# A change to a kernel

A Trainium2 kernel in raw Bass. Each change is traced through the code before it is run; then its result is given, and at the end why.

## The inputs

From the reference program:

~~~python
kernel_name = 'mk_decoder_preln_d2_seqx_r8_6d664f'
~~~

The reference program's inputs, by name, type and shape:

~~~text
x: float32 [2, 512, 128]
ctx_768: float32 [2, 77, 96]
L0_attn_cons_vec: float32 [16]
L0_attn_Wq: float32 [128, 128]
L0_attn_bq: float32 [128]
L0_attn_Wk: float32 [128, 128]
L0_attn_bk: float32 [128]
L0_attn_Wv: float32 [128, 128]
L0_attn_bv: float32 [128]
L0_attn_cg_W: float32 [128, 16]
L0_attn_cg_b: float32 [16]
L0_attn_am_W: float32 [16, 16]
L0_attn_am_b: float32 [16]
L0_attn_ca_Win: float32 [128, 384]
L0_attn_ca_bin: float32 [384]
L0_attn_ca_Wout: float32 [128, 128]
L0_attn_ca_bout: float32 [128]
L0_attn_mc_Win: float32 [128, 384]
L0_attn_mc_bin: float32 [384]
L0_attn_mc_Wout: float32 [128, 128]
L0_attn_mc_bout: float32 [128]
L0_attn_Wo: float32 [128, 128]
L0_attn_bo: float32 [128]
L0_xattn_Wq: float32 [128, 128]
L0_xattn_bq: float32 [128]
L0_xattn_Wk: float32 [96, 128]
L0_xattn_bk: float32 [128]
L0_xattn_Wv: float32 [96, 128]
L0_xattn_bv: float32 [128]
L0_xattn_Wo: float32 [128, 128]
L0_xattn_bo: float32 [128]
L0_ffn_centroids: float32 [8, 128]
L0_ffn_routing_bias: float32 [8]
L0_ffn_Wfc_r: float32 [8, 512, 128]
L0_ffn_Wproj_r: float32 [8, 128, 512]
L0_ffn_Wfc_sh: float32 [2, 512, 128]
L0_ffn_Wproj_sh: float32 [2, 128, 512]
L1_attn_qkv_w: float32 [384, 128]
L1_attn_qkv_b: float32 [384]
L1_attn_proj_w: float32 [128, 128]
L1_attn_proj_b: float32 [128]
L1_xattn_Wq: float32 [128, 128]
L1_xattn_bq: float32 [128]
L1_xattn_Wk: float32 [96, 128]
L1_xattn_bk: float32 [128]
L1_xattn_Wv: float32 [96, 128]
L1_xattn_bv: float32 [128]
L1_xattn_W1: float32 [128, 256]
L1_xattn_b1: float32 [256]
L1_xattn_W2: float32 [256, 128]
L1_xattn_b2: float32 [128]
L1_ffn_Wg: float32 [16, 128]
L1_ffn_W1: float32 [16, 128, 128]
L1_ffn_W2: float32 [16, 64, 128]
L1_ffn_Ws1: float32 [128, 256]
L1_ffn_Ws2: float32 [128, 128]
~~~

## The kernel

This version passes the check below. Parts that the changes do not touch are left out, as marked.

~~~python
from contextlib import ExitStack
import numpy as np
import concourse.bass as bass
from concourse import mybir
F32 = mybir.dt.float32
BF16 = mybir.dt.bfloat16
F32R = mybir.dt.float32r
ALU = mybir.AluOpType
ACT = mybir.ActivationFunctionType
AX = mybir.AxisListType
P = 128
D = 128
NB, S = 2, 512
NT = NB * S // P
TPB = S // P
HALF = 512
# ... lines 17 to 23 left out
class Sems:
    def __init__(self, nc, ctx):
        self.nc, self.ctx, self.made = nc, ctx, {}
    def __call__(self, name):
        if name not in self.made:
            self.made[name] = self.nc.alloc_semaphore(name=name)
# ... lines 30 to 37 left out
        self.eng, self.sem, self.n = eng, sem, 0
# ... lines 39 to 43 left out
    def __init__(self, K, tag, banks=(0, 1)):
        self.K, self.tag, self.banks = K, tag, banks
# ... lines 46 to 49 left out
        self.xn_ready = K.sem(f"{tag}_xn_ready")
        self.turned = K.sem(f"{tag}_turned")
        self.h_ready = K.sem(f"{tag}_h_ready")
        self.h_by_dve = K.sem(f"{tag}_h_by_dve")
    def table(self, act):
        K, nc = self.K, self.K.nc
        nc.scalar.activation(K.warm[:, :], K.eps[:, :], ACT.Sqrt)
    def stats(self, dve, b):
        K, nc = self.K, self.K.nc
# ... lines 59 to 64 left out
        K, nc = self.K, self.K.nc
# ... lines 66 to 73 left out
        K, nc = self.K, self.K.nc
# ... lines 75 to 81 left out
        K, nc = self.K, self.K.nc
# ... lines 83 to 86 left out
    def evacuate(self, act, b, bank=None):
        K, nc = self.K, self.K.nc
        bank = self.banks[b] if bank is None else bank
# ... lines 90 to 95 left out
    def turn(self, pe, b, bank=None):
        K, nc = self.K, self.K.nc
        bank = self.banks[b] if bank is None else bank
        for i in range(b * TPB, (b + 1) * TPB):
            pe.wait_ge(self.xn_ready, i + 1)
            nc.tensor.transpose(K.ps[:, bank, P * (i % TPB):P * (i % TPB) + P], K.xn[:, i, :],
                                K.ident[:, :]).then_inc(self.turned, 1)
    def tensor(self, pe):
        for b in range(NB):
            self.turn(pe, b)
# ... lines 106 to 112 left out
    def __init__(self, q, k, v, rows, heads, hd, b, key_tiles, q0, k0, out, scale, width, mparts, after=()):
# ... lines 114 to 116 left out
        self.after = after
# ... lines 118 to 140 left out
class PairJob(Job):
    SIDE, STEP, PARTS = 64, 8, 6
# ... lines 143 to 155 left out
class CrossJob(Job):
    stride = CTX_PAD
    STEP, PARTS = 4, 3
# ... lines 159 to 168 left out
    def __init__(self, q, k, v, strip, b, out, scale, mparts, first=0, count=4):
        super().__init__(q, k, v, 32, list(range(4 * strip + first, 4 * strip + first + count)), 8, b, KEY_TILES, b * S,
                         b * S, out, scale, 32, mparts)
        self.strip, self.first = strip, first
# ... lines 173 to 181 left out
class Attention:
    A_SLOTS, B_SLOTS, P_SLOTS = 2, 3, 10
# ... lines 184 to 188 left out
    def __init__(self, K, tag, jobs, lead, lead_blocks, probs, osb, negmax, prologue=(), extras=None, held=(), evacuate_on_vector=False,
                 busy=(0, 0, 7), within=0):
        self.evacuate_on_vector, self.within = evacuate_on_vector, within
        self.K, self.jobs, self.lead, self.lead_blocks = K, jobs, lead, lead_blocks
# ... lines 193 to 223 left out
        extras = extras or {}
# ... lines 225 to 244 left out
        order, jobs = self.order, self.jobs
# ... lines 246 to 258 left out
        for first, end in zip(starts, starts[1:]):
# ... lines 260 to 304 left out
    def mx(self, u):
        G = self.jobs[u].G
# ... lines 307 to 310 left out
        before = self.free_at[step][0]
# ... lines 312 to 324 left out
        K, nc, ps = self.K, self.K.nc, self.K.ps
# ... lines 326 to 392 left out
    def vector(self, dve):
        nc, ps = self.K.nc, self.K.ps
        turned = 0
        for step in self.order:
# ... lines 397 to 429 left out
            elif kind == "T":
# ... lines 431 to 435 left out
                inv = self.K.inv[:, 0:TPB * G].rearrange("p (t j) -> p t j", t=TPB)
# ... lines 437 to 444 left out
    def scalar(self, act):
        nc, ps = self.K.nc, self.K.ps
        for step in self.order:
# ... lines 448 to 452 left out
            if kind == "B":
                kt, _ = job.units[i]
# ... lines 455 to 463 left out
            elif kind == "M":
                slot = u % (self.lead + 1)
# ... lines 466 to 476 left out
    def sync(self, sp):
        for step in self.order:
# ... lines 479 to 485 left out
            slot = u % (self.lead + 1)
# ... lines 487 to 492 left out
class Stacks:
    def __init__(self, K, tag, items, slots, bufs, bank):
        self.K, self.items, self.slots, self.bank = K, items, slots, bank
        self.full, self.rest, self.parts = bufs
        self.projected = K.sem(f"{tag}_projected")
        self.gate_done = K.sem(f"{tag}_gate_done")
        self.f_by_act = K.sem(f"{tag}_f_by_act")
        self.f_by_dve = K.sem(f"{tag}_f_by_dve")
        self.part1_done = K.sem(f"{tag}_part1_done")
        self.rest_done = K.sem(f"{tag}_rest_done")
        self.part2_done = K.sem(f"{tag}_part2_done")
        self.part3_done = K.sem(f"{tag}_part3_done")
        self.v_done = K.sem(f"{tag}_v_done")
        self.cut = [n for n, it in enumerate(items) if it["kind"] in "qk"]
        self.stacked = [K.sem(f"{tag}_stacked{i}") for i in range(len(self.cut))]
    def number(self, n, test):
        return sum(bool(test(it)) for it in self.items[:n + 1])
# ... lines 510 to 512 left out
        it = self.items[n]
# ... lines 514 to 520 left out
    def stacked_when(self, n):
        parts = self.items[n]["parts"]
# ... lines 523 to 525 left out
    def _part(self, n, i):
        it, slot = self.items[n], self._m(n) % self.slots
        parts = self.parts[:, slot, :]
        if it["parts"] == 3:
            parts = parts.bitcast(BF16)
        return parts[:, i * HALF:i * HALF + it["cols"]]
# ... lines 532 to 536 left out
        K, nc, it = self.K, self.K.nc, self.items[n]
        bank = self.bank(n)
# ... lines 539 to 546 left out
    def act_first(self, act, n):
        K, nc, it = self.K, self.K.nc, self.items[n]
        if it["kind"] == "v":
            return
        cols = it["cols"]
        product = K.ps[:, self.bank(n), 0:cols]
        if it["kind"] == "gate":
            act.wait_ge(self.projected, n + 1)
            gates = self.number(n, lambda x: x["kind"] == "gate")
            if gates > 1:
                act.wait_ge(self.f_by_dve, gates - 1)
            nc.scalar.activation(K.gate[:, 0:cols], product, ACT.Sigmoid, bias=it["bias"]).then_inc(self.gate_done, 1)
            return
        full = self.full[:, self._m(n) % self.slots, 0:cols]
        if it.get("gated"):
            act.wait_ge(self.f_by_dve, self.number(n, lambda x: x.get("gated")))
            nc.scalar.copy(self._part(n, 0), full).then_inc(self.part1_done, 1)
# ... lines 564 to 566 left out
        nc.scalar.activation(full, product, ACT.Identity, bias=it["bias"]).then_inc(self.f_by_act, 1)
        nc.scalar.activation(self._part(n, 0), product, ACT.Identity, bias=it["bias"]).then_inc(self.part1_done, 1)
    def act_second(self, act, n):
        nc, it = self.K.nc, self.items[n]
        if it["kind"] in "qk" and it["parts"] == 3:
            act.wait_ge(self.rest_done, self._m(n) + 1)
            nc.scalar.copy(self._part(n, 1), self.rest[:, self._m(n) % self.slots, 0:it["cols"]]) \
                .then_inc(self.part2_done, 1)
    def dve_read(self, dve, n):
        K, nc, it = self.K, self.K.nc, self.items[n]
        bank = self.bank(n)
        if it["kind"] == "v":
            dve.wait_ge(self.projected, n + 1)
            for t, (at, size) in enumerate(it["tiles"]):
                last = nc.vector.tensor_tensor(
                    it["dst"](t, size),
                    K.ps[0:size, bank, t * D:(t + 1) * D].rearrange("p (h d) -> p h d", d=it["hd"]),
                    it["bias"][0:size, :].rearrange("p (h d) -> p h d", d=it["hd"]), ALU.add)
            last.then_inc(self.v_done, 1)
        elif it.get("gated"):
            dve.wait_ge(self.projected, n + 1)
            dve.wait_ge(self.gate_done, self.number(n, lambda x: x["kind"] == "gate"))
            self._slot_free(dve, n)
            cols = it["cols"]
# ... lines 591 to 614 stand in the diff
        it = self.items[n]
        if it.get("step"):
            pairs = PAIRS if it["parts"] == 3 else PASSES
            places = [(pair[it["kind"] == "k"], it["stack"][c::it["step"], :, it["s0"]:it["s0"] + it["cols"]])
                      for c, pair in enumerate(pairs)]
# ... lines 620 to 627 left out
    def load(self, eng, n, first=0, end=None):
        it = self.items[n]
# ... lines 630 to 632 left out
        if it.get("filled"):
            eng.wait_ge(*it["filled"])
        for part, dst in self.loads(n)[first:end]:
            if part == 0:
                eng.wait_ge(self.part1_done, m + 1)
            elif count == 2:
                eng.wait_ge(self.rest_done, m + 1)
            else:
                eng.wait_ge((self.part2_done, self.part3_done)[part - 1], self.threes(n))
# ... lines 642 to 647 left out
def clear_v(ops, chain, v, hd):
    chain(ops.memset(v[:, :, :, :, :].rearrange("p b t h w -> p (b t h w)"), 0.0))
    chain(ops.memset(v[:, :, :, :, hd:hd + 1].rearrange("p b t h w -> p (b t h) w"), 1.0))
PAIR_SIDES, STRIP_SIDES = 2, 4
def interleaved(nc, out, w, moving, sides):
    size = P // sides
    for s in range(sides):
        last = nc.tensor.matmul(out[s * size:(s + 1) * size], w[:, s::sides], moving, start=True, stop=True,
                                skip_group_check=True)
# ... lines 657 to 669 left out
HIGH, LOW = 0, 1
PASSES = [(HIGH, HIGH), (HIGH, LOW), (LOW, HIGH)]
def as_f32(ap):
    return ap.bitcast(F32)
def three_passes(nc, out, weights, moving, start, stop):
    for i, (a, b) in enumerate(PASSES):
        last = nc.tensor.matmul(out, weights(a), moving(b), start=(start and i == 0), stop=(stop and i == 2),
                                skip_group_check=True)
# ... lines 678 to 685 left out
def keep_busy(K, bank, count):
    for _ in range(count):
        K.nc.tensor.matmul(K.ps[:, bank, 3 * P:4 * P], K.squares[:, 0, :], K.squares[:, 1, :], start=True, stop=True,
                           skip_group_check=True)
def turn_tiles(nc, pe, K, src, bank0, ready, sem, first=0, count=NT):
# ... lines 691 to 705 left out
def decoder_kernel(nc, A, out):
    ctx = ExitStack()
    with ctx:
        K = Kernel()
        K.nc = nc
        K.sem = Sems(nc, ctx)
        def sb(name, shape, dt=F32, where=ctx):
            return where.enter_context(nc.sbuf_tensor(name, shape, dt))
        K.ps = ctx.enter_context(nc.psum_tensor("ps", [P, 8, 512], F32))
        K.x_tok = sb("x_tok", [P, NT, D])
        K.h_ft = sb("h_ft", [P, NB * S])
        K.xn = sb("xn", [P, NT, D])
        K.stats = sb("stats", [P, NT, 6])
        K.mv = sb("mv", [P, NT, 2])
        K.std = sb("std", [P, 2, NT])
        K.eps = sb("eps", [P, 1])
        K.warm = sb("warm", [P, 1])
        K.ident = sb("ident", [P, P])
        K.inv = sb("inv", [P, 64])
        K.by_strip = sb("columns_by_strip", [P, len(COLUMNS)])
        K.gate = sb("gate", [P, HALF])
        y_ft = sb("y_ft", [CTX_D, NB * CTX_LEN])
        tok_a = sb("tok_a", [P, NT, D])
        ft_a = sb("ft_a", [P, NB * S])
        W, col, row = {}, {}, {}
# ... lines 731 to 735 left out
        K.squares = squares_sb
# ... lines 737 to 756 left out
        gated_tiles = region.tiles("gated", ([P, NB, 8, S], BF16), ([P, NB, 8, S], BF16), ([P, NB, TPB, 16, 32], F32))
# ... lines 758 to 766 left out
        wide = WideCross(K, sb, W, col, row, y_ft, tok_a, ft_a, h2, wfc, routing_b)
# ... lines 768 to 781 left out
        Q = QuantTiles(K, sb)
        X = CrossTiles(K, sb, W, row, y_ft)
# ... lines 784 to 798 left out
class GatedAttention(Attention):
    lead_growth = 4
    FILL_BANK = 6
    def __init__(self, K, stk, stk_prologue, bufs, jobs, lead, prologue, extras, held, W, col, row, wide):
        self.wide = wide
        self.own_bank = {wide.TURN: 4, wide.Q: 5, wide.SCORES: 7}
        self.stk, self.stk_prologue, self.W, self.col, self.row = stk, stk_prologue, W, col, row
        self.tok_a, self.tok_b, self.ft_a, self.c_ft = bufs[3:]
# ... lines 807 to 821 left out
        kind, u, i = step
        if kind == "P" and u >= self.stk_prologue:
            return self.stk.read_when(u)
        if kind in "CD":
# ... lines 826 to 829 left out
    def read(self, step):
        return self.free_at[step][1]
    def last_turned(self, eng, b, meta):
        u = max(n for n, j in enumerate(self.jobs) if j.b == b and j.meta == meta)
        eng.wait_ge(*self.free_at["T", u, 0][1])
    def extra_tensor(self, pe, step):
        K, nc, ps, bank = self.K, self.K.nc, self.K.ps, self.bank_of.get(step)
        kind, b, i = step
        if kind == "P":
            if b >= self.stk_prologue:
                self.slot_free(pe, step)
            if b == self.stk_prologue:
                pe.wait_ge(*self.late_loaded)
            if b == 7:
                self.ln.wait_half(pe, 1)
# ... lines 845 to 850 stand in the diff
            self.wide.tensor(pe, b, i, self.own_bank.get(i, bank))
        if kind not in "CD":
            return
# ... lines 854 to 860 left out
        elif i == 1:
            pe.wait_ge(*self.read((kind, b, 0)))
# ... lines 863 to 871 left out
    def extra_scalar(self, act, step):
        kind, b, i = step
        if kind == "P":
            self.stk.act_first(act, b)
        elif kind == "Q":
            self.stk.act_second(act, b)
        elif kind == "L":
            self.stk.load(act, b, 3)
        elif kind == "X":
            if i == WideCross.FIRST:
                act.wait_ge(self.experts_loaded, 32)
# ... lines 883 to 889 stand in the diff
            self.load_experts(act, i)
        elif kind in "CD" and i == 0:
            act.wait_ge(self.mix_ready, self.mix_at[step])
            if kind == "D":
                act.wait_ge(self.mix_read_dve, self.read(("C", b, 1))[1])
            self.K.nc.scalar.copy(self.ft_a[:, b * S:(b + 1) * S], self.K.ps[:, self.bank_of[step], :]) \
                .then_inc(self.mix_read_act, 1)
    def extra_vector(self, dve, step):
# ... lines 898 to 904 stand in the diff
            self.wide.vector(dve, b, i, self.own_bank.get(i, self.bank_of.get(step)))
        if kind not in "CD" or i == 0:
            return
# ... lines 908 to 913 left out
        elif kind == "C":
            dve.wait_ge(*self.read((kind, b, 1)))
# ... lines 916 to 918 left out
            dve.wait_ge(*self.read(step))
            nc.vector.engine_nop().then_inc(self.c_ready, 1)
        elif i == 1:
            nc.vector.tensor_scalar(self.ft_a[:, half], product, self.col["L0_attn_mc_bout"], META_W, ALU.add,
                                    ALU.mult).then_inc(self.mix_read_dve, 1)
            dve.wait_ge(*self.read(step))
# ... lines 925 to 929 left out
                                    ALU.add).then_inc(self.bias_added, 1)
        else:
            dve.wait_ge(self.bias_added, b + 1)
# ... lines 933 to 938 stand in the diff
            if n < self.stk_prologue:
                self.stk.load(sp, n, 0, 3)
            else:
                self.stk.load(sp, n)
def gated_attention(K, sb, st, A, W, col, row, packed, tok_a, ft_a, w_ident, x_loaded, w_loaded, gated_tiles, wide, wfc, wproj,
# ... lines 944 to 949 left out
    v4 = sb("v_wide", [P, NB, TPB, 4, 64], F32, st)
# ... lines 951 to 957 left out
    made_q, made_k, made_wide, made_v = (K.sem(x) for x in ("made_q", "made_k", "made_wide", "made_v"))
    items = []
    def q_or_k(kind, w, b, stack, hd, parts, h=None, **more):
        weights, bias = W["L0_attn_" + w][:, :], "L0_attn_" + w.replace("W", "b")
        items.append(dict(kind=kind, w=weights, sides=PAIR_SIDES if parts == 3 else 1,
                          bias=(col_at if parts == 3 else col)[bias], h=h or K.h_ft, t0=b * S, cols=S, s0=0,
                          stack=stack[:, b, :, :], hd=hd, parts=parts, **more))
    def v_of(w, b, v, hd, h=None, **more):
        items.append(dict(kind="v", w=W["L0_attn_" + w][:, :], bias=row["L0_attn_" + w.replace("W", "b")],
                          h=h or K.h_ft, cols=S, hd=hd, tiles=[(b * S + t * P, P) for t in range(TPB)],
                          dst=lambda t, size: v[0:size, b, t, :, 0:hd], **more))
    wide_q, wide_k = as_f32(q4[:, :, :, :]), as_f32(k4[:, :, :, :])
    for b in range(NB):
        q_or_k("k", "Wk", b, k16, 8, 3, step=8, filled=(made_k, 1))
        items.append(dict(kind="gate", w=W["L0_attn_cg_W"][:, :], bias=gate_bias[:, :], h=K.h_ft, t0=b * S,
                          cols=S, sides=PAIR_SIDES))
        q_or_k("q", "Wq", b, q16, 8, 3, gated=True, step=8, filled=(made_q, 1))
        v_of("Wv", b, v16, 8)
        q_or_k("q", "ca_Wq", b, wide_q, 32, 2)
        q_or_k("k", "ca_Wk", b, wide_k, 32, 2, filled=(made_wide, 1))
        v_of("ca_Wv", b, v4, 32)
    for b in range(NB):
# ... lines 980 to 986 stand in the diff
        out = []
        when = [stk.stacked_when(n) for n in first[:2]] + [stk.v_when(first[2])]
        groups = [(g, 4) for g in range(0, 16, 4)] if kind == "gated" else [(0, 2), (2, 2)]
        if kind == "gated" and b == 0:
# ... lines 991 to 1002 left out
    jobs = []
# ... lines 1004 to 1008 left out
    def item_steps(first, n, at, extras, gap=2):
# ... lines 1010 to 1013 left out
    extras = {}
# ... lines 1015 to 1026 left out
    prologue = [("P", n, 0) for n in range(PROLOGUE)]
    last_gated = max(u for u, j in enumerate(jobs) if j.out is tok_a)
    extras["after", ("E", last_gated, 0)] = [("F", last_gated, 0), ("F", last_gated, 1)]
    X = WideCross
    extras.setdefault(100, []).append(("X", 0, X.KV))
    extras["held", held] += [("X", 0, X.NORM)]
    extras["after", ("A", held, 1)] = [("X", 0, X.TURN)]
    extras["after", ("A", held, 3)] = [("X", 0, X.Q)]
    extras["after", ("A", held + 1, 1)] = [("X", 0, X.SCORES)]
    extras["after", ("M", held + 1, 0)] = [("K", 4, 3)]
    for at, step in ((178, X.PROBS), (182, X.VALUES), (186, X.OUT), (191, X.STATS2)):
# ... lines 1038 to 1045 stand in the diff
        tile, name = ((wfc, "L0_ffn_Wfc"), (wproj, "L0_ffn_Wproj"))[i]
        act.dma_start(tile[:, :, :], A[name]).then_inc(ffn0_loaded, 16)
    att.load_experts = load_experts
    att.experts_loaded = ffn0_loaded
    ln = LayerNorm(K, "ln0")
    x_second = K.sem("x_second")
# ... lines 1052 to 1058 stand in the diff
        return tile[:, :] if len(tile.shape) == 2 else tile[:, :, :]
    with nc.Block() as block:
        @block.sync
        def _(sp):
# ... lines 1063 to 1073 left out
        def _(act):
            act.dma_start(K.x_tok[:, TPB:NT, :], x_tiles[:, TPB:NT, :]).then_inc(x_second, 16)
# ... lines 1076 to 1084 left out
        def _(pool):
            made = Chain(pool, w_ident)
            made(nc.gpsimd.memset(K.eps[:, :], EPS))
            made(nc.gpsimd.memset(K.ident[:, :], 0.0))
            made(nc.gpsimd.affine_select(out=K.ident[:, :], in_=K.ident[:, :], compare_op=ALU.not_equal, fill=1.0,
# ... lines 1090 to 1112 stand in the diff
        def _(dve):
            fill_stack(nc.vector, q16, 0).then_inc(made_q, 1)
            for b in range(NB):
                dve.wait_ge((x_loaded, x_second)[b], 16)
                ln.stats(dve, b)
            for b in range(NB):
                ln.normalise(dve, b)
            dve.wait_ge(gate_ready, 3)
            summed = Chain(dve, gate_sum)
            summed(nc.vector.tensor_copy(by_pair[:, :], K.ps[:, 7, 32:32 + len(COLUMNS)]))
# ... lines 1123 to 1131 stand in the diff
        @block.sync
        def _(sp):
            att.sync(sp)
        @block.scalar
        def _(act):
            att.scalar(act)
        @block.tensor
        def _(pe):
            att.tensor(pe)
        @block.vector
        def _(dve):
# ... lines 1143 to 1154 left out
class WideCross:
    NORM, TURN, Q, SCORES, PROBS, VALUES, OUT, STATS2, TURN2, LOW, KV, RAW, FIRST = range(13)
    EXPERTS = 8
    SCALE = 16.0 ** -0.5
    def __init__(self, K, sb, W, col, row, y_ft, tok_a, ft_a, h2, wfc, routing_b):
        self.wfc, self.routing_b = wfc, routing_b
        self.first = sb("first_expert", [P, 2, 512], F32R)
        self.raw, self.biased = sb("raw", [P, NT, self.EXPERTS]), sb("biased", [P, NT, self.EXPERTS])
        self.K, self.W, self.col, self.row, self.y_ft = K, W, col, row, y_ft
        self.tok_a, self.ft_a, self.h2 = tok_a, ft_a, h2
        self.k = sb("k_all", [P, NB * CTX_LEN])
        self.v = sb("v_all", [CTX_LEN, NB, D])
        self.red = sb("red_all", [P, 3, NT])
        self.ln, self.ln2 = LayerNorm(K, "ln1"), LayerNorm(K, "ln2")
# ... lines 1169 to 1175 stand in the diff
              self.VALUES: n["o_out"], self.OUT: n["added"], self.TURN2: n["h_high"], self.KV: n["v_out"],
              self.RAW: n["biased"]}
        return (by[i], b + 1) if i in by else None
# ... lines 1179 to 1182 left out
    def turned(self):
        return self.K.gate[0:CTX_LEN, :]
    def tensor(self, pe, b, i, bank):
        K, nc, n, W = self.K, self.K.nc, self.n, self.W
# ... lines 1187 to 1197 left out
        elif i == self.Q:
            pe.wait_ge(self.ln.h_ready, b + 1)
            nc.tensor.matmul(K.ps[:, bank, :], W["L0_xattn_Wq"][:, :], K.h_ft[:, half], start=True, stop=True) \
                .then_inc(n["q_done"], 1)
        elif i == self.SCORES:
            pe.wait_ge(n["k_out"], 1)
            pe.wait_ge(n["q_out"], b + 1)
            for t in tiles:
                last = nc.tensor.matmul(K.ps[:, bank, t * keys:(t + 1) * keys], self.q(b)[:, t * P:(t + 1) * P],
                                        self.k[:, b * keys:(b + 1) * keys], start=True, stop=True,
                                        skip_group_check=True)
            last.then_inc(n["s_done"], 1)
        elif i == self.PROBS:
# ... lines 1211 to 1214 left out
            last.then_inc(n["turned"], 1)
# ... lines 1216 to 1237 left out
        K, nc, n = self.K, self.K.nc, self.n
# ... lines 1239 to 1268 left out
        K, nc, n, red = self.K, self.K.nc, self.n, self.red
# ... lines 1270 to 1315 left out
            nc.vector.tensor_tensor(x, x, K.xn[:, t, :], ALU.add).then_inc(n["residual"], 1)
# ... lines 1317 to 1329 left out
def top2(nc, dve, K, sb, st, tag, E, keys):
# ... lines 1331 to 1336 left out
    def number(ops):
        for e in range(E):
            ops.memset(down[:, :, e:e + 1], float(E - e)).then_inc(numbered, 1)
    def run(t=slice(0, NT)):
        top, some, ours = best[:, t], hit[:, t, :], keys[:, t, :]
        wide = top.unsqueeze(2).broadcast_to([P, t.stop - t.start, E])
# ... lines 1343 to 1363 left out
        self.ends = sb("x_ends", [P, 2, NB])
# ... lines 1365 to 1367 left out
        self.ident = sb("ident_bf16", [P, P], BF16)
# ... lines 1369 to 1401 left out
class CrossTiles:
# ... lines 1403 to 1415 left out
    def constants(self, pool):
        ops, chain = self.K.nc.gpsimd, Chain(pool, self.n["made"])
# ... lines 1418 to 1423 left out
    def project(self, pe, bank):
# ... lines 1425 to 1427 left out
        for b in range(NB):
            nc.tensor.matmul(K.ps[0:CTX_LEN, bank, 256 + b * D:256 + (b + 1) * D],
                             self.y_ft[:, b * CTX_LEN:(b + 1) * CTX_LEN], self.W["L1_xattn_Wv"][:, :], start=True,
                             stop=True, skip_group_check=True).then_inc(self.n["projected"], 1)
    def first_parts(self, act, bank):
# ... lines 1433 to 1435 left out
        nc.scalar.activation(self.full[:, :], product, ACT.Identity, bias=bias).then_inc(self.n["full"], 1)
        nc.scalar.activation(self.parts[:, HIGH, :], product, ACT.Identity, bias=bias).then_inc(self.n["first"], 1)
    def split(self, pool):
        pool.wait_ge(self.n["full"], 1)
        pool.wait_ge(self.n["first"], 1)
        self.K.nc.gpsimd.tensor_tensor(self.parts[:, LOW, :], self.full[:, :], as_f32(self.parts[:, HIGH, :]),
                                       ALU.subtract).then_inc(self.n["second"], 1)
# ... lines 1443 to 1463 left out
def experts_gelu(K, sb, st, W, A, routing_b, wfc, wproj, h2, ffn0_loaded, nc, Q, X, weights, columns_sb, wide, ft_a, col,
                 row, late, rest_loaded):
    E, NS, FT = 8, 2, 4
    SLOTS, LAG, WS = 6, 3, 3
    hid = sb("hid", [P, SLOTS, 512], F32, st)
    wfc2 = sb("wfc2", [P, WS - 1, 2, 512], F32R, st)
    comb = sb("comb", [P, NT, E], F32, st)
    raw, tmp = wide.raw, wide.biased
    rs = sb("rs", [P, NT, E], F32, st)
# ... lines 1473 to 1479 stand in the diff
    run, chain, number = top2(nc, nc.vector, K, sb, st, "f0", E, keys[:, :, :])
    quantised = K.sem("weights_quantised")
    quantised_steps = WeightQuant.COUNT * WeightQuant.STEPS
    order = list(range(E, E + NS)) + list(range(E))
# ... lines 1484 to 1496 left out
    meta = slice(S, 2 * S)
# ... lines 1498 to 1502 left out
    def split(k):
        return wide.first if k % WS == 0 else wfc2[:, k % WS - 1, :, :]
    def cut_high(act, k):
        if k >= WS:
            act.wait_ge(n["fc_done"], FT * (k - WS + 1))
        nc.scalar.copy(split(k)[:, HIGH, :], wfc[:, work[k][0], :]).then_inc(wide.n["w_high"], 1)
    def cut_low(dve, k):
        dve.wait_ge(wide.n["w_high"], k + 1)
        nc.vector.tensor_tensor(split(k)[:, LOW, :], wfc[:, work[k][0], :], as_f32(split(k)[:, HIGH, :]),
                                ALU.subtract).then_inc(wide.n["w_low"], 1)
    with nc.Block() as block:
        @block.tensor
        def _(pe):
            def fc(m):
                g = m // FT
                b = work[g][1]
                if m % (FT * PER_BATCH) == 0:
                    pe.wait_ge(wide.n["h_low"], b + 1)
                if m >= 4:
                    pe.wait_ge(n["gelu_done"], m - 3)
                if m % FT == 0:
                    pe.wait_ge(wide.n["w_low"], g + 1)
# ... lines 1525 to 1527 left out
            def proj(m):
# ... lines 1529 to 1533 left out
                for i in range(TPB):
                    last = nc.tensor.matmul(K.ps[:, y_bank(g), i * P:(i + 1) * P], hid[:, m % SLOTS, i * P:(i + 1) * P],
                                            wproj[:, FT * e + f, :], start=(f == 0 and i == 0), stop=(f == FT - 1),
                                            skip_group_check=True)
                last.then_inc(n["hid_used"], 1)
# ... lines 1539 to 1547 stand in the diff
                        last = nc.tensor.matmul(K.ps[:, MIX_BANK, t * P:(t + 1) * P],
                                                ft_a[:, S + t * P:S + (t + 1) * P], W["L0_attn_Wo"][:, :], start=True,
                                                stop=True, skip_group_check=True)
# ... lines 1551 to 1555 left out
                if m == BIAS_AT:
                    for a in range(3):
                        nc.tensor.transpose(K.ps[0:1, 6, a * P:(a + 1) * P], columns_sb[:, bias0 + a:bias0 + a + 1],
                                            K.ident[:, :]).then_inc(n["bias_turned"], 1)
                if m == BIAS_AT + 4:
                    pe.wait_ge(n["bias_out"], 3)
                    pe.wait_ge(quantised, quantised_steps)
                    for a in range(WeightQuant.COUNT):
                        nc.tensor.transpose(K.ps[:, 6, a * P:(a + 1) * P], weights.out[:, a, :], K.ident[:, :]) \
                            .then_inc(n["wT_turned"], 1)
                if m == CROSS_AT:
                    pe.wait_ge(wide.n["biased"], NB)
                    X.project(pe, 7)
                if m == NEXT_AT:
                    pe.wait_ge(n["wT_out"], 3)
# ... lines 1571 to 1580 left out
        def _(act):
# ... lines 1582 to 1584 left out
            def sigmoids(b):
                t = tiles_of(b)
                act.wait_ge(wide.n["biased"], b + 1)
# ... lines 1588 to 1635 left out
        def _(pool):
# ... lines 1637 to 1642 left out
        def _(sp):
# ... lines 1644 to 1648 left out
        def _(dve):
            def best_two(b):
# ... lines 1651 to 1659 left out
                nc.vector.tensor_tensor(g2[:, 4, t], g2[:, 1, t], g2[:, 2, t], ALU.subtract).then_inc(n["gathered"], 1)
# ... lines 1661 to 1675 left out
            def x_ends(b):
                dve.wait_ge(next_ln.h_ready, b + 1)
                half = K.h_ft[:, b * S:(b + 1) * S]
                nc.vector.tensor_reduce(Q.ends[:, 0, b:b + 1], half, AX.X, ALU.min, negate=True).then_inc(n["ends"], 1)
                nc.vector.tensor_reduce(Q.ends[:, 1, b:b + 1], half, AX.X, ALU.max).then_inc(n["ends"], 1)
            def step(i):
                wide.vector(dve, 1, i, BANKS.get(i))
            def add_expert(g):
# ... lines 1684 to 1687 left out
                else:
                    dve.wait_ge(wide.n["residual"], b + 1)
# ... lines 1690 to 1697 left out
                                                          scalar=comb[:, t, e:e + 1], in1=K.x_tok[:, t, :],
                                                          op0=ALU.mult, op1=ALU.add)
                last.then_inc(n["y_read"], 1)
# ... lines 1701 to 1707 stand in the diff
            nc.vector.scalar_tensor_tensor(out=ft_a[:, meta], in0=mixed, scalar=1.0 - META_W, in1=ft_a[:, meta],
                                           op0=ALU.mult, op1=ALU.add).then_inc(n["attended"], 1)
            nc.vector.tensor_tensor(x, x, row["L0_attn_bo"].unsqueeze(1).broadcast_to([P, TPB, D]), ALU.add) \
# ... lines 1711 to 1758 left out
class Ranges:
    NEG_MIN, MAX, SCALE, INV, LOW, HIGH = range(6)
# ... lines 1761 to 1767 left out
    def follow(self, chain, ends=None):
        t, vec = self.tile, self.nc.vector
        neg_min, top, scale, inv, low, high = (t[:, i, :] for i in range(6))
# ... lines 1771 to 1777 left out
    def follow_ints(self, chain):
        t, vec = self.tile, self.nc.vector
        neg_min, top, scale, inv, zero, high = (t[:, i, :] for i in range(6))
# ... lines 1781 to 1818 left out
    def tensor(self, pe, ends):
        K, nc, n = self.K, self.K.nc, self.n
        pe.wait_ge(self.reduced, 1)
        nc.tensor.transpose(K.ps[0:n, self.bank, 0:P], ends, K.ident[:, :]).then_inc(self.turned, 1)
        pe.wait_ge(self.diagonal, 1)
        nc.tensor.matmul(K.ps[:, self.bank, P:P + n], self.ones[0:n, :], self.tops[0:n, 1:1 + n], start=True,
                         stop=True, skip_group_check=True).then_inc(self.spread, 1)
# ... lines 1826 to 1833 left out
def quantised_attention(K, sb, st, row, Q, tok_a, ft_a, nc, tiles_of_region):
    T = NB * S
    q, k, t, ints, x_scaled, xq, w_high, w_low, w_v, o_ints = tiles_of_region
# ... lines 1837 to 1862 left out
    att = QuantAttention(K, "attq", jobs, 2, 8, *attention_buffers(sb, "q", st), evacuate_on_vector=True,
# ... lines 1864 to 1867 left out
    with nc.Block() as block:
        @block.tensor
        def _(pe):
            for b in range(NB):
                nc.tensor.matmul(K.ps[:, BANK[2] + b, :], Q.ones_row[0:1, 0:P],
                                 Q.bias[0:1, 2, :].unsqueeze(1).broadcast_to([1, TPB, D]), start=True, stop=False,
                                 skip_group_check=True)
            pe.wait_ge(n["w_high"], 1)
            for a in range(2):
                for b in range(NB):
                    pe.wait_ge(n["x_quant"], b + 1)
                    nc.tensor.matmul(K.ps[:, BANK[a] + b, :], w_high[:, a, :], xq[:, half(b)], start=False, stop=False,
                                     skip_group_check=True)
                    pe.wait_ge(n["w_low"], 1)
                    nc.tensor.matmul(K.ps[:, BANK[a] + b, :], w_low[:, a, :], xq[:, half(b)], start=False, stop=True,
                                     skip_group_check=True).then_inc((n["q_done"], n["k_done"])[a], 1)
# ... lines 1884 to 2015 left out
class HeadsTail:
    TURN, UP_A, UP_B, DOWN, STATS, TURN_H, LOW, RAW = range(8)
# ... lines 2018 to 2044 left out
    def tensor(self, pe, b, i, bank):
        K, nc, n = self.K, self.K.nc, self.n
        half = slice(b * S, (b + 1) * S)
        if i == self.TURN:
            for t in range(TPB):
                last = nc.tensor.transpose(K.ps[:, bank, t * P:(t + 1) * P], self.tok_a[:, b * TPB + t, :],
                                           K.ident[:, :])
            last.then_inc(n["o_turned"], 1)
        elif i in (self.UP_A, self.UP_B):
            f = i - self.UP_A
            if f == 0:
                pe.wait_ge(self.rest_loaded, 16 * 6)
                pe.wait_ge(n["o_out"], b + 1)
            nc.tensor.matmul(K.ps[:, bank, :], self.xw1[:, f * P:(f + 1) * P], self.ft_a[:, half], start=True,
                             stop=True).then_inc(n["up_done"], 1)
        elif i == self.DOWN:
            pe.wait_ge(n["up_out"], 2 * b + 2)
            for t in range(TPB):
                for f in range(2):
                    last = nc.tensor.matmul(K.ps[:, bank, t * P:(t + 1) * P],
                                            self.relu[:, f, b * S + t * P:b * S + (t + 1) * P], self.xw2[:, f, :],
                                            start=(f == 0), stop=(f == 1), skip_group_check=True)
            last.then_inc(n["y_done"], 1)
        elif i == self.TURN_H:
            self.ln.turn(pe, b, bank)
        elif i == self.RAW:
            pe.wait_ge(n["h_high"], b + 1)
            for t in range(TPB):
                last = nc.tensor.matmul(K.ps[:, bank, t * self.EXPERTS:(t + 1) * self.EXPERTS],
                                        K.h_ft[:, b * S + t * P:b * S + (t + 1) * P], self.centroids[:, :],
                                        start=True, stop=True, skip_group_check=True)
            last.then_inc(n["raw_done"], 1)
# ... lines 2077 to 2217 left out
def experts_silu(K, sb, st, W, w2, ws2, out, nc, Q, hid, tail):
    E, NP_ = 16, 8
    SLOTS, LAG, PARTS = 6, 3, 72
# ... lines 2221 to 2494 left out
~~~

## The check

Each version is built for the chip and then run in the instruction-level simulator with its race detector on. The run must end, and the outputs must be finite and agree with the reference within bounds. A version can fail by a data race, a semaphore race, a deadlock, NaN or inf, wrong values, a read of memory that it has not written, or a refusal by the build. The simulator fills memory that was never written with NaN and refuses most reads of bytes that still belong to an earlier tile.

## Change 1, to the kernel above

~~~diff
--- before.py
+++ after.py
@@ -591,24 +591,34 @@
             nc.vector.scalar_tensor_tensor(out=self.full[:, self._m(n) % self.slots, 0:cols],
                                            in0=K.ps[:, bank, 0:cols], scalar=it["bias"], in1=K.gate[:, 0:cols],
                                            op0=ALU.add, op1=ALU.mult).then_inc(self.f_by_dve, 1)
-    def split(self, eng, ops, first=0, end=None):
-        for m, n in list(enumerate(self.cut))[first:end]:
-            it = self.items[n]
-            slot, cols = m % self.slots, it["cols"]
-            full, rest = self.full[:, slot, 0:cols], self.rest[:, slot, 0:cols]
-            eng.wait_ge(self.part1_done, m + 1)
-            if it.get("gated"):
-                eng.wait_ge(self.f_by_dve, self.number(n, lambda x: x.get("gated")))
-            else:
-                eng.wait_ge(self.f_by_act, self.number(n, lambda x: x["kind"] in "qk" and not x.get("gated")))
-            if it["parts"] == 2:
-                ops.tensor_tensor(self._part(n, 1), full, as_f32(self._part(n, 0)), ALU.subtract) \
-                    .then_inc(self.rest_done, 1)
-                continue
+    def cut_rest(self, eng, ops, m):
+        n = self.cut[m]
+        it = self.items[n]
+        slot, cols = m % self.slots, it["cols"]
+        full, rest = self.full[:, slot, 0:cols], self.rest[:, slot, 0:cols]
+        eng.wait_ge(self.part1_done, m + 1)
+        if it.get("gated"):
+            eng.wait_ge(self.f_by_dve, self.number(n, lambda x: x.get("gated")))
+        else:
+            eng.wait_ge(self.f_by_act, self.number(n, lambda x: x["kind"] in "qk" and not x.get("gated")))
+        if it["parts"] == 2:
+            ops.tensor_tensor(self._part(n, 1), full, as_f32(self._part(n, 0)), ALU.subtract) \
+                .then_inc(self.rest_done, 1)
+        else:
             ops.tensor_tensor(rest, full, self._part(n, 0), ALU.subtract).then_inc(self.rest_done, 1)
-            eng.wait_ge(self.rest_done, m + 1)
-            eng.wait_ge(self.part2_done, self.threes(n))
-            ops.tensor_tensor(self._part(n, 2), rest, self._part(n, 1), ALU.subtract).then_inc(self.part3_done, 1)
+    def cut_last(self, eng, ops, m):
+        n = self.cut[m]
+        it = self.items[n]
+        if it["parts"] == 2:
+            return
+        rest = self.rest[:, m % self.slots, 0:it["cols"]]
+        eng.wait_ge(self.rest_done, m + 1)
+        eng.wait_ge(self.part2_done, self.threes(n))
+        ops.tensor_tensor(self._part(n, 2), rest, self._part(n, 1), ALU.subtract).then_inc(self.part3_done, 1)
+    def split(self, eng, ops, first):
+        for m in range(first, len(self.cut)):
+            self.cut_rest(eng, ops, m)
+            self.cut_last(eng, ops, m)
     def threes(self, n):
         return self.number(n, lambda x: x["kind"] in "qk" and x["parts"] == 3)
     def loads(self, n):
@@ -845,6 +855,12 @@
             if self.stk.items[b].get("meta") is not None:
                 pe.wait_ge(self.c_ready, self.stk.items[b]["meta"] + 1)
             self.stk.pe_project(pe, b)
+            if b == self.stk_prologue - 1:
+                self.ln.turn(pe, 1)
+        if kind == "W":
+            pe.wait_ge(*self.read(("D", b, 0)))
+            nc.tensor.matmul(ps[:, self.FILL_BANK, :], self.W["L0_attn_mc_Wout"][:, :],
+                             self.ft_a[:, b * S:(b + 1) * S], start=True, stop=True).then_inc(self.wide.n["meta_done"], 1)
         if kind == "X":
             if bank is not None:
                 self.slot_free(pe, step)
@@ -883,7 +899,7 @@
             self.wide.scalar(act, b, i, self.own_bank.get(i, self.bank_of.get(step)))
             if i == WideCross.NORM:
                 self.K.nc.scalar.activation(self.K.warm[:, :], self.K.eps[:, :], ACT.Exp)
-            if i == WideCross.FIRST:
+            if i == WideCross.TURN2:
                 self.K.nc.scalar.activation(self.K.warm[:, :], self.K.eps[:, :], ACT.Sigmoid)
         elif kind == "F":
             act.wait_ge(self.pv_done, self.pv_at[b, TPB - 1] + 1)
@@ -898,7 +914,7 @@
         K, nc = self.K, self.K.nc
         kind, b, i = step
         if kind == "P":
-            self.stk.dve_read(dve, b)
+            self.prologue_vector(dve, b) if b < self.stk_prologue else self.stk.dve_read(dve, b)
         if kind == "X":
             if i == WideCross.NORM:
                 dve.wait_ge(*self.read(("D", b, 2)))
@@ -933,6 +949,20 @@
             tiles = K.x_tok[:, b * TPB:(b + 1) * TPB, :]
             nc.vector.tensor_tensor(tiles, tiles, product.rearrange("p (t d) -> p t d", d=D),
                                     ALU.add).then_inc(self.mix_read_dve, 1)
+    def prologue_vector(self, dve, item):
+        K, nc, stk = self.K, self.K.nc, self.stk
+        if item == 0:
+            stk.cut_rest(dve, nc.vector, 0)
+        elif item == 2:
+            stk.dve_read(dve, 2)
+            stk.cut_last(dve, nc.vector, 0)
+            stk.cut_rest(dve, nc.vector, 1)
+        elif item == 3:
+            stk.cut_last(dve, nc.vector, 1)
+            dve.wait_ge(*self.cleared)
+            stk.dve_read(dve, 3)
+            dve.wait_ge(self.ln.turned, NT)
+            nc.vector.tensor_copy(K.h_ft[:, HALF:2 * HALF], K.ps[:, self.ln.banks[1], :]).then_inc(self.ln.h_by_dve, 1)
     def extra_sync(self, sp, step):
         kind, n, _ = step
         if kind == "Q":
@@ -980,7 +1010,7 @@
         q_or_k("q", "mc_Wq", b, wide_q, 32, 2, h=c_ft, meta=b)
         q_or_k("k", "mc_Wk", b, wide_k, 32, 2, h=c_ft, meta=b, filled=(made_wide, 1))
         v_of("mc_Wv", b, v4, 32, h=c_ft, meta=b)
-    PROLOGUE = 4
+    PROLOGUE, PROLOGUE_CUTS = 4, 2
     stk = Stacks(K, "stk0", items, 2, stack_buffers(sb, "0", 2, st),
                  lambda n: 2 + n if n < PROLOGUE else att.bank_of["P", n, 0])
     def jobs_of(kind, b, first):
@@ -1038,8 +1068,9 @@
         extras.setdefault(at, []).append(("X", 0, step))
     extras["after", ("E", len(jobs) - 1, 0)] = [("X", 0, X.TURN2)]
     extras["after", ("T", len(jobs) - 1, 0)] = [("X", 0, X.LOW), ("X", 0, X.RAW)]
-    extras["end"].append(("X", 0, X.FIRST))
-    prologue += [(kind, n, 0) for kind in "QL" for n in range(PROLOGUE)]
+    extras["end"] += [("K", 4, 7), ("W", 1, 0), ("K", 6, 7), ("X", 0, X.FIRST)]
+    prologue[2:2] = [("Q", 0, 0)]
+    prologue += [("Q", 2, 0), ("L", 0, 0), ("L", 2, 0)]
     bufs = (*attention_buffers(sb, "0", st), tok_a, tok_b, ft_a, c_ft)
     att = GatedAttention(K, stk, PROLOGUE, bufs, jobs, 2, prologue, extras, (held,), W, col, row, wide)
     def load_experts(act, i):
@@ -1052,7 +1083,10 @@
     gate_ready, gate_sum = K.sem("gate_ready"), K.sem("gate_sum")
     late_loaded = K.sem("late_loaded")
     att.ln = ln
+    jobs[0].after = [*jobs[0].after, (ln.h_by_dve, 1)]
+    att.cleared = (made_v, 5)
     att.late_loaded = (late_loaded, 16 * (len(packed) - 3))
+    FIRST_BUSY = 22
     squares = packed[0][0]
     x_tiles = A["x"].rearrange("b (t p) d -> p (b t) d", p=P)
     def whole(tile):
@@ -1090,23 +1124,28 @@
                                          base=0, pattern=[[-1, P]], channel_multiplier=1))
             fill_stack(nc.gpsimd, k16, 1).then_inc(made_k, 1)
             filled = Chain(pool, made_v)
+            clear_v(nc.gpsimd, filled, v4, 32)
+            filled(nc.gpsimd.memset(K.inv[:, :], 1.0))
+            pool.wait_ge(ln.xn_ready, NT)
             clear_v(nc.gpsimd, filled, v16, 8)
-            clear_v(nc.gpsimd, filled, v4, 32)
-            nc.gpsimd.memset(K.inv[:, :], 1.0).then_inc(made_v, 1)
             pool.wait_ge(made_v, 5)
             nc.gpsimd.memset(wide_k[96:128, :, :, :], 1.0).then_inc(made_wide, 1)
             pool.wait_ge(made_wide, 1)
-            stk.split(pool, nc.gpsimd)
+            stk.split(pool, nc.gpsimd, PROLOGUE_CUTS)
         @block.tensor
         def _(pe):
             pe.wait_ge(w_ident, 3)
+            for _ in range(FIRST_BUSY):
+                nc.tensor.matmul(K.ps[:, att.FILL_BANK, 3 * P:4 * P], K.ident[:, :], K.ident[:, :], start=True, stop=True,
+                                 skip_group_check=True)
+            ln.turn(pe, 0)
             pe.wait_ge(w_loaded, 16 * 4)
             interleaved(nc, K.ps[:, 7, 0:1], W["L0_attn_am_W"], W["L0_attn_cons_vec"][:, :], PAIR_SIDES) \
                 .then_inc(gate_ready, 1)
             for at, sides in ((32, PAIR_SIDES), (64, STRIP_SIDES)):
                 interleaved(nc, K.ps[:, 7, at:at + len(COLUMNS)], K.ident, packed[1][0][:, :], sides) \
                     .then_inc(gate_ready, 1)
-            ln.tensor(pe)
+            keep_busy(K, att.FILL_BANK, 4)
             ln.wait_half(pe, 0)
             att.tensor(pe)
         @block.vector
@@ -1123,9 +1162,6 @@
             nc.vector.tensor_copy(K.by_strip[:, :], K.ps[:, 7, 64:64 + len(COLUMNS)])
             summed(nc.vector.tensor_tensor(gate_bias[:, :], K.ps[:, 7, 0:1], col_at["L0_attn_am_b"], ALU.add))
             summed(nc.vector.tensor_tensor(gate_bias[:, :], gate_bias[:, :], col_at["L0_attn_cg_b"], ALU.add))
-            dve.wait_ge(ln.turned, NT)
-            nc.vector.tensor_copy(K.h_ft[:, HALF:2 * HALF], K.ps[:, ln.banks[1], :]).then_inc(ln.h_by_dve, 1)
-            dve.wait_ge(made_v, 5)
             att.vector(dve)
 def attention_block(nc, att):
     with nc.Block() as block:
@@ -1169,7 +1205,7 @@
         self.n = {x: K.sem("x0_" + x) for x in (
             "kv_done", "k_out", "v_out", "q_done", "q_out", "s_done", "max_done", "shifted", "exp_done", "sum_done",
             "inverted", "normed", "turned", "p_out", "o_done", "o_out", "bias_added", "y_done", "added", "h_high",
-            "h_low", "residual", "raw_done", "raw_out", "biased", "w_high", "w_low")}
+            "h_low", "residual", "raw_done", "raw_out", "biased", "w_high", "w_low", "meta_done")}
     def freed(self, b, i):
         n = self.n
         by = {self.TURN: self.ln.h_ready, self.Q: n["q_out"], self.SCORES: n["shifted"], self.PROBS: n["p_out"],
@@ -1473,7 +1509,7 @@
     keys = sb("keys", [P, NT, E], F32, st)
     g2 = sb("g2", [P, 6, NT], F32, st)
     n = {k: K.sem("f0_" + k) for k in ("sig1", "sig2", "gathered", "e_done", "comb_ready", "fc_done", "gelu_done", "hid_used", "y_read", "constants",
-                                       "bias_turned", "bias_out", "wT_turned", "wT_out", "ends", "meta_done",
+                                       "bias_turned", "bias_out", "wT_turned", "wT_out", "ends",
                                        "meta_out", "mixed", "attended", "bias_added", "x_added")}
     next_ln = LayerNorm(K, "ln3", banks=(6, 7))
     bias0 = COLUMNS.index("L1_attn_bq")
@@ -1539,9 +1575,6 @@
             for m in range(M + LAG):
                 if m < M:
                     fc(m)
-                if m == 0:
-                    nc.tensor.matmul(K.ps[:, 6, :], W["L0_attn_mc_Wout"][:, :], ft_a[:, meta], start=True, stop=True) \
-                        .then_inc(n["meta_done"], 1)
                 if m == 2:
                     pe.wait_ge(n["attended"], 1)
                     for t in range(TPB):
@@ -1701,7 +1734,7 @@
             quantise = Chain(dve, quantised)
             hot = None
             x = K.x_tok[:, TPB:NT, :]
-            dve.wait_ge(n["meta_done"], 1)
+            dve.wait_ge(wide.n["meta_done"], 1)
             nc.vector.tensor_scalar(ft_a[:, meta], K.ps[:, 6, :], col["L0_attn_mc_bout"], META_W, ALU.add, ALU.mult) \
                 .then_inc(n["meta_out"], 1)
             dve.wait_ge(n["meta_out"], 1)
~~~

### Trace

1. Hunks in order.
- `split` becomes `cut_rest`, `cut_last` and `split(first)`; it touches `full`, `rest`, `parts`, `rest_done` and `part3_done`.
- `extra_tensor`: `ln.turn(pe, 1)` after item 3 (bank 1), and a new "W" matmul into bank 6 with `wide.n["meta_done"]`.
- `extra_scalar`: the Sigmoid warm-up moves from FIRST to TURN2.
- `extra_vector` and `prologue_vector`: DVE cuts m=0 and m=1, then does the v read and the `h_ft` copy.
- `PROLOGUE_CUTS` = 2; `extras["end"]` gains K, W and K; the prologue becomes P0 P1 Q0 P2 P3 Q2 L0 L2.
- `jobs[0].after` gains `(ln.h_by_dve, 1)`; `att.cleared` is `(made_v, 5)`.
- Pool: v4, inv, a wait, v16, then `stk.split(..., 2)`.
- PE: 22 fills on bank 6, `ln.turn(pe, 0)` moved up, four keep-busy matmuls.
- DVE: the `h_ft` copy and the `made_v` wait leave the block head.
- Experts: the `meta_done` name and its matmul move out.

2. Prologue by hand. Items are 0 = k (3 parts, m=0), 1 = gate, 2 = gated q (3 parts, m=1), 3 = v. ACT at P0 raises `f_by_act` to 1 and `part1_done` to 1. DVE at P0 runs `cut_rest(0)`, waiting `part1_done` ≥ 1 and `f_by_act` ≥ 1, and raises `rest_done` to 1. ACT at P1 does the sigmoid (`gate_done` 1). ACT at Q0 waits `rest_done` ≥ 1 and raises `part2_done` to 1. DVE at P2 waits `projected` ≥ 3 and `gate_done` ≥ 1, writes full slot 1 and raises `f_by_dve` to 1. `cut_last(0)` then waits `part2_done` ≥ 1, which Q0 gave. ACT at P2 waits `f_by_dve` ≥ 1 and raises `part1_done` to 2; DVE `cut_rest(1)` takes it and raises `rest_done` to 2.

3. At P3 DVE's `cut_last(1)` waits `part2_done` ≥ 2. ACT returns at once for the v item, then Q2 waits `rest_done` ≥ 2, already given. There is no cycle. L0 needs `part3_done` 1 and L2 needs 2, both raised by DVE without needing L. SP takes Q0 and then Q2 with the same waits. The dropped Q1, Q3, L1 and L3 belong to the gate and v items: `act_second` does nothing for them, and `self.cut` gives them no stack to load.

4. DVE same-engine reads: does DVE read its own fresh bytes unguarded? The Trainium skill (the vector engine page) warns that its pipeline flush does not protect such a read. `cut_rest(1)` reads full slot 1 after `eng.wait_ge(self.f_by_dve, 1)`, and `cut_last` reads `rest` after `eng.wait_ge(self.rest_done, m + 1)`. Both are fenced. The operands are SBUF tensors for a subtract, legal on DVE.

5. Two engines now raise `rest_done`: DVE for 1 and 2, Pool from 3. Can Pool's increment meet ACT's wait for 2? Pool's m=2 (item 4) waits `part1_done` ≥ 3. ACT issues that after Q2, whose wait `rest_done` ≥ 2 is already over, so Pool comes later. For `part3_done`, Pool's first is item 7 at m=4. That needs `part1_done` 5, past ACT's slot reuse of m=3 in slot 1. The body of `_slot_free` is left out. Even without it, ACT's L2 waits `part3_done` ≥ 2 before item 4 in ACT's order, so DVE's two increments come first. The same chain orders DVE's reads of slots 0 and 1 before Pool's later work.

6. The Pool chain: `clear_v` for v4 gives 2, inv gives 3, v16 gives 5. `pool.wait_ge(ln.xn_ready, NT)` needs 8; DVE normalises both halves before its `gate_ready` wait, so nothing circles back. v16 is first written by DVE in `dve_read(3)`, after `dve.wait_ge(*self.cleared)`. v4 and inv are used by DVE only later in that order. `k16` is filled before, and its load waits `made_k`.

7. The head of PE: `w_ident` ≥ 3 covers eps, the zeroed ident and the select, so the 22 fills read a finished `K.ident`. They write bank 6, columns 384:512; no printed reader touches it then. `ln.turn(pe, 0)` waits `xn_ready` 1 to 4. `keep_busy` reads `K.squares` after `w_loaded` ≥ 64; which loads make up that count is left out. `squares = packed[0][0]`, and the late set is `len(packed) - 3`, which fits it being early. `gate_ready` still reaches 3.

8. Bank 1 and the second half of `h_ft`: PE turns it after projecting item 3, raising `turned` to 8. DVE waits NT = 8 and copies. Items 0 to 3 read half 0 only (b = 0); item 7 is the first of b = 1, and there `self.ln.wait_half(pe, 1)` stands. Can PE overwrite bank 1 while DVE copies? Formerly q's stack came behind the copy in DVE order; now `dve_read(2)` comes before it. `jobs[0].after = [*jobs[0].after, (ln.h_by_dve, 1)]` replaces that order. The lines that consume `after` are left out; the list is set before `att.tensor(pe)` is traced. Items from 4 on go to slots chosen in unseen code.

9. The "W" step: `pe.wait_ge(*self.read(("D", b, 0)))` with b = 1. For D with i = 0 the reader is ACT's copy into `ft_a[:, 512:1024]`, which raises `mix_read_act`. The old code read the same half after the block, with no other printed producer. Is D,1,0 ahead of W in PE order? `extras["end"]` existed earlier and is extended at its tail; its contents are left out. On other engines, kind "W" falls through: `if kind not in "CD" or i == 0: return` on DVE, no branch on ACT.

10. Could ("K", 6, 7) destroy the result in bank 6? If its fields were bank 6 and count 7, columns 384:512 would be lost. The default `busy=(0, 0, 7)` carries 7 in last place, and ("K", 4, 3), ("K", 4, 7), ("K", 6, 7) read naturally as count then bank. The dispatching line is left out. On that reading the fills go to bank 7, whose SCORES reader through `own_bank` is long past; RAW takes a slot bank.

11. Experts: DVE waits `wide.n["meta_done"]` ≥ 1, then reads `K.ps[:, 6, :]`. Its name is in the WideCross list and W raises it once. The block boundary also lies between. The m == 2 matmul still waits `attended`. fc(0) formerly ran before the bank 6 matmul; if it used bank 6, the meta result would have replaced its output before gelu, so that bank is not fc's. Later bias transposes come after as before.

12. Sigmoid warm-up: ACT writes `K.warm` only, and the build places table loads before every activation that needs one. It is a matter of time.

13. Weighing: every new wait has a producer earlier in a consistent order, and the shared semaphores are serialised by ACT's Q2 and L2. The riskiest new access is PE's reuse of bank 1 against DVE's late `h_ft` copy, closed by the extra `(ln.h_by_dve, 1)` on job 0. The residue is the unseen K dispatch and slot choice. The forecast is a pass.

Verdict before the run: it passes the check (chance of passing: 82 in 100).

### Result

The version passed the check. It also gave the right result on a Trainium2 chip.

## Why change 1 passed

A near version failed with a data race:

~~~text
PsumBankConflict: PSUM bank conflict (core 0): PE WRITE(ps) and the earlier DVE READ(ps) both use PSUM bank 1, partitions 0-31, and nothing orders them: the earlier instruction is DVE instruction #41 and engine PE is only synchronized with DVE instructions through #40.
Prior Instruction I-2506 : DVE TensorCopy wait:S[ln0_turned]>=8 out=[dt.float32@h_ft_set+512:[[1024, 128], [1, 512]]] in=[dt.float32@ps_set+512:[[4096, 128], [1, 512]]]  update:S[ln0_h_by_dve]++1
[cut]
~~~

From that version to this one:

~~~diff
--- before.py
+++ after.py
@@ -1084,4 +1084,5 @@
     late_loaded = K.sem("late_loaded")
     att.ln = ln
+    jobs[0].after = [*jobs[0].after, (ln.h_by_dve, 1)]
     att.cleared = (made_v, 5)
     att.late_loaded = (late_loaded, 16 * (len(packed) - 3))
~~~

Change 1 moves the DVE copy of `h_ft`'s second half from bank 1. It now runs inside `prologue_vector` at item 3, behind `stk.dve_read(dve, 2)`, both `cut_last` calls and `stk.dve_read(dve, 3)`.

Previously the copy preceded every DVE instruction of `att.vector`. Any PE wait that led back to DVE's write of the gated q or of v therefore also implied that the copy was done. The gated q and v are now written before the copy, so that implication is gone, while PE may soon write bank 1 again.

The new `jobs[0].after = [*jobs[0].after, (ln.h_by_dve, 1)]` restores the order. The copy itself raises `h_by_dve`.

The near version lacks just that line. Its message names a PE write to bank 1, partitions 0-31, against DVE #41, a TensorCopy that waits `ln0_turned` >= 8 and raises `ln0_h_by_dve`. PE was synchronized with DVE only through #40. The PE instruction is not printed; it is likely one of job 0's first matmuls into bank 1, since adding the wait to that job cured it.

The deciding rule is in the message: two engines on one PSUM bank and partitions must be ordered. The Trainium skill's PSUM page says the same per bank and 32-partition quadrant, and says the hardware does not stall. This version also ran correctly on a chip. The near version on a chip: not run.

The trace in hindsight. The forecast was right. Step 8 decided it: it asked whether PE could overwrite bank 1 during the copy, saw that `dve_read(2)` now comes first, and named the added wait.

Several rested on left-out lines: the consumer of `after` (step 8), the `loads` list behind the `part3_done` waits of L0 and L2 (steps 3 and 5), the order and reader of D,1,0 (step 9), and the meaning of ("K", 6, 7) together with RAW's bank (step 10).

The pass settles for the simulator that the job-level wait comes early enough, that W's result in bank 6 survives until DVE reads it, and that the prologue does not deadlock. The chip run shows a right result there too.

To carry over. When a PSUM read moves later in its engine's queue, past an instruction whose semaphore used to imply it, check that the next writer of that bank is still ordered behind the read, for example by a wait on a semaphore raised by the read itself.
